# A change to a kernel

A Trainium2 kernel in Tile. Each change is traced through the code before it is run; then its result is given, and at the end why.

## The inputs

From the reference program:

~~~python
kernel_name = 'mk_decoder_preln_d4_seqx_r8_42da43'
~~~

The reference program's inputs, by name, type and shape:

~~~text
x: float32 [128, 64, 128]
ctx_1024: float32 [128, 64, 128]
mask_Bx1xSxS2_bf0: bool [128, 1, 64, 64]
L0_attn_Wq: float32 [128, 128]
L0_attn_Wk: float32 [128, 128]
L0_attn_Wv: float32 [128, 128]
L0_attn_Wo: float32 [128, 128]
L0_attn_bo: float32 [128]
L0_attn_Aq: float32 [16, 128]
L0_attn_Bq: float32 [128, 16]
L0_attn_Ak: float32 [16, 128]
L0_attn_Bk: float32 [128, 16]
L0_attn_Av: float32 [16, 128]
L0_attn_Bv: float32 [128, 16]
L0_attn_Ao: float32 [16, 128]
L0_attn_Bo: float32 [128, 16]
L0_xattn_w_q: float32 [128, 128]
L0_xattn_b_q: float32 [128]
L0_xattn_w_k: float32 [128, 128]
L0_xattn_b_k: float32 [128]
L0_xattn_w_v: float32 [128, 128]
L0_xattn_b_v: float32 [128]
L0_xattn_w_o: float32 [128, 128]
L0_xattn_b_o: float32 [128]
L0_ffn_gate_weight: float32 [64, 128]
L0_ffn_e_bias: float32 [64]
L0_ffn_w1: float32 [64, 64, 128]
L0_ffn_w2: float32 [64, 128, 64]
L0_ffn_w3: float32 [64, 64, 128]
L0_ffn_shared_gate: float32 [128, 128]
L0_ffn_shared_up: float32 [128, 128]
L0_ffn_shared_down: float32 [128, 128]
L1_attn_qkv_w: float32 [384, 128]
L1_attn_qkv_b: float32 [384]
L1_attn_proj_w: float32 [128, 128]
L1_attn_proj_b: float32 [128]
L1_attn_rel_pos_emb: float32 [255, 128]
L1_xattn_Wq: float32 [128, 128]
L1_xattn_bq: float32 [128]
L1_xattn_Wk: float32 [128, 128]
L1_xattn_bk: float32 [128]
L1_xattn_Wv: float32 [128, 128]
L1_xattn_bv: float32 [128]
L1_xattn_gamma: float32 [128]
L1_xattn_beta: float32 [128]
L1_ffn_w_gate: float32 [512, 128]
L1_ffn_w_up: float32 [512, 128]
L1_ffn_w_down: float32 [128, 512]
L2_attn_wq: float32 [128, 128]
L2_attn_wk: float32 [32, 128]
L2_attn_wv: float32 [32, 128]
L2_attn_wo: float32 [128, 128]
L2_xattn_wq: float32 [128, 128]
L2_xattn_wk: float32 [128, 128]
L2_xattn_wv: float32 [128, 128]
L2_xattn_wo: float32 [128, 128]
L2_xattn_bo: float32 [128]
L2_ffn_gate_w: float32 [16, 128]
L2_ffn_up_w: float32 [16, 512, 128]
L2_ffn_up_b: float32 [16, 512]
L2_ffn_gw: float32 [16, 512, 128]
L2_ffn_gb: float32 [16, 512]
L2_ffn_down_w: float32 [16, 128, 512]
L2_ffn_down_b: float32 [16, 128]
L2_ffn_sh_gate_w: float32 [256, 128]
L2_ffn_sh_up_w: float32 [256, 128]
L2_ffn_sh_down_w: float32 [128, 256]
L3_attn_Wq: float32 [128, 128]
L3_attn_bq: float32 [128]
L3_attn_Wk: float32 [8, 128]
L3_attn_Wv: float32 [8, 128]
L3_attn_bv: float32 [8]
L3_attn_Wo: float32 [128, 128]
L3_attn_bo: float32 [128]
L3_xattn_wq_w: float32 [128, 128]
L3_xattn_wq_b: float32 [128]
L3_xattn_wk_w: float32 [128, 128]
L3_xattn_wk_b: float32 [128]
L3_xattn_wv_w: float32 [128, 128]
L3_xattn_wv_b: float32 [128]
L3_xattn_wo_w: float32 [128, 128]
L3_xattn_wo_b: float32 [128]
L3_xattn_ln_g: float32 [128]
L3_xattn_ln_b: float32 [128]
L3_ffn_Wq: float32 [128, 128]
L3_ffn_Wk: float32 [128, 128]
L3_ffn_Wv: float32 [128, 128]
L3_ffn_Wo: float32 [128, 128]
L3_ffn_g1: float32 [128]
L3_ffn_b1: float32 [128]
L3_ffn_g2: float32 [128]
L3_ffn_b2: float32 [128]
L3_ffn_Wg: float32 [128, 8]
L3_ffn_W1: float32 [8, 128, 64]
L3_ffn_W2: float32 [8, 64, 128]
~~~

## The kernel

This version passes the check below. Parts that the changes do not touch are left out, as marked.

~~~python
from contextlib import ExitStack
import numpy as np
import concourse.bass as bass
import concourse.tile as tile
from concourse import mybir
F32 = mybir.dt.float32
BF16 = mybir.dt.bfloat16
I32 = mybir.dt.int32
U32 = mybir.dt.uint32
U8 = mybir.dt.uint8
AF = mybir.ActivationFunctionType
ALU = mybir.AluOpType
# ... lines 13 to 15 left out
P = 128
# ... lines 17 to 19 left out
G = 4
# ... lines 21 to 24 left out
RSQRT8 = float(np.float32(1.0) / np.float32(np.sqrt(8.0)))
# ... lines 26 to 47 left out
class Decoder:
    def __init__(self, ctx, tc, t, out, nt):
        self.tc, self.nc, self.t, self.out = tc, tc.nc, t, out
        self.nt, self.ng = nt, nt // G
# ... lines 52 to 63 left out
        self.causal = consts[:, 256:320]
# ... lines 65 to 89 left out
        nc.vector.tensor_copy(self.causalh, self.causal)
# ... lines 91 to 122 left out
    def three(self, rows, pool, name):
        nc = self.nc
        k, n = rows.shape
        with self.tc.tile_pool(name=f"{name}_t", bufs=1) as tp:
# ... lines 127 to 161 left out
    def norm_act(self, dst, src, stats):
# ... lines 163 to 167 left out
        for i in range(G):
            nc.scalar.activation(
                dst[:, i, :], src[:, i, :], AF.Identity, bias=nb[:, i : i + 1],
                scale=rs[:, i : i + 1],
            )
    def norm(self, dst, src, stats=None):
# ... lines 174 to 179 left out
    def turned(self, src, pool, tag, scale=None, bias=None, name="xT"):
# ... lines 181 to 183 left out
            nc.tensor.transpose(ps[:, i * P : (i + 1) * P], src[:, i, :], self.ident)
        dst = pool.tile([P, W], F32, tag=tag, name=name)
        if scale is None and bias is None:
            nc.scalar.copy(dst, ps)
        else:
            nc.scalar.activation(
                dst, ps, AF.Identity, bias=0.0 if bias is None else bias,
                scale=1.0 if scale is None else scale,
            )
        return dst
    def chain(self, name, subs, hooks=None, before=None, late=None, spare=None):
        nc, tc = self.nc, self.tc
        with ExitStack() as c:
            pool = lambda *a, **k: c.enter_context(tc.tile_pool(*a, **k))
            table = lambda: nc.scalar.preload_act_table_set("natural_log_exp_and_others")
            if before is None:
                tc.keep_in_program_order(table())
            c.enter_context(tc.manual_schedule())
            wp = pool(name=f"{name}_w", bufs=1)
            makers, subs = subs, []
            def setup():
                subs.extend(make(wp) for make in makers)
            if before is not None:
                before(setup)
                table()
            else:
                with tc.tile_pool(name=f"{name}_pw", bufs=2, space=PSUM) as self.pS:
                    setup()
            self.kept = 6 if name == "l1" else 5
            self.gp = pool(name=f"{name}_g", bufs=2)
            self.pS = pool(name=f"{name}_ps", bufs=4, space=PSUM)
            self.pT = pool(name=f"{name}_pt", bufs=1, space=PSUM)
            self.pO = pool(name=f"{name}_po", bufs=2, space=PSUM)
            ng = self.ng * len(subs)
            groups = [
                dict(subs[i // self.ng], n=i, g=i % self.ng) for i in range(ng)
            ]
            at = lambda i: groups[i] if 0 <= i < ng else None
            do = lambda f, i: f(groups[i]) if 0 <= i < ng else None
# ... lines 223 to 229 stand in the diff
            def feed(q):
                if q["n"] < self.ng:
                    q["fed"] = []
                    for i, table in enumerate(tables):
                        tag = ["am", "fed"][i]
                        add = self.gp.tile([P, 2 * G, S], F32, tag=tag, name=f"fed{i}")
                        add = add.rearrange("p (g a) k -> p g (a k)", g=G)
                        self.load_rows(add, table, q["g"], nc.scalar)
                        q["fed"].append(add)
            def fed(q):
                if q["n"] < self.ng:
                    xg = self.x[:, q["g"] * G : (q["g"] + 1) * G, :]
                    engine = nc.vector if q["n"] < 2 else nc.gpsimd
                    for add in q.pop("fed"):
                        engine.tensor_tensor(out=xg, in0=xg, in1=add, op=ALU.add)
            def once(f, i):
                if 0 <= i < ng and f.__name__ not in groups[i]:
                    groups[i][f.__name__] = True
                    f(groups[i])
            def hooked(half, u):
                for q in groups[max(0, (u - far) // 2) : u // 2 + 1]:
                    f = q.get("hooks", {}).get((half, u - 2 * q["n"]))
                    if f is not None:
                        f(q)
            for u in range(-10, max(nu + 6, nu + far - 1)):
                odd = u % 2
                e = u // 2
                now, then = unit(u), unit(u - 1)
                linear = now and now["kind"] == "linear"
                if odd:
                    if not linear:
                        once(self.normed, e + 3)
                else:
                    do(feed, e + 5)
                    do(fed, e + 4)
                    do(self.fetched, e + 3)
                    do(self.inner, e + 2)
                    if not linear:
                        once(self.measured, e + 3)
                hooked("a", u)
                if now:
                    self.weights(u, 0, now)
                if unit(u + 1):
                    self.maxima(u + 1, unit(u + 1))
                if then:
                    self.mix(u - 1, 1, then)
                    self.divide(u - 1, then)
                if now:
                    self.weights(u, 1, now)
                if odd:
                    do(self.finished, e - 1)
                    if linear:
                        once(self.normed, e + 3)
                    do(self.projected, e + 2)
                    do(self.biased, e + 2)
                else:
                    do(self.valued, e + 1)
                    do(self.turned_in, e + 2)
                    if linear:
                        once(self.measured, e + 3)
                hooked("b", u)
                if now:
# ... lines 292 to 298 stand in the diff
                        once(self.normed, e + 3)
                hooked("c", u)
                if spare is not None and u >= nu + 4:
                    spare(u - nu - 4)
    def place(self):
        return self.pS.tile([P, 512], F32, tag="ps", name="ps")
    def fetched(self, q):
        g = q["g"]
        if q["source"] == "ctx":
            q["srcT"] = self.gp.tile([P, W], F32, tag="cT", name="cT", bufs=3)
            self.nc.sync.dma_start(out=q["srcT"], in_=self.t["ctxT"][:, g * W : (g + 1) * W])
        if q["kind"] == "linear":
            q["um"] = self.gp.tile([P, 2 * G, S], U8, tag="um", name="um", bufs=3)
            for i in range(2):
                self.nc.sync.dma_start(
                    out=q["um"][i * S : (i + 1) * S],
                    in_=self.t["maskT"][:, g * 2 * G : (g + 1) * 2 * G, :],
                )
    def measured(self, q):
        g = q["g"]
        q["stats"] = self.stats(self.x[:, g * G : (g + 1) * G, :])
    def normed(self, q):
        g = q["g"]
        q["xn"] = self.gp.tile([P, G, P], F32, tag="xn", name="xn", bufs=self.kept)
        norm = self.norm_act if q.get("norm") == "act" else self.norm
        norm(q["xn"], self.x[:, g * G : (g + 1) * G, :], q["stats"])
        q["inner"] = q["xn"]
        if q.get("affine") is not None:
            q["stats"] = self.stats(q["xn"])
    def inner(self, q):
        if q.get("affine") is not None:
            q["inner"] = self.gp.tile([P, G, P], F32, tag="xi", name="xi", bufs=1)
            self.norm(q["inner"], q["xn"], q["stats"])
    def biased(self, q):
        if q.get("bo") is not None:
            g = q["g"]
            xg = self.x[:, g * G : (g + 1) * G, :]
            self.nc.gpsimd.tensor_tensor(out=xg, in0=xg, in1=bc(q["bo"], 1, G), op=ALU.add)
    def turned_in(self, q):
        ps = self.place()
# ... lines 339 to 343 left out
        if q.get("affine") is not None:
            scale, bias = q["affine"]
            self.nc.scalar.activation(q["xT"], ps, AF.Identity, bias=bias, scale=scale)
# ... lines 347 to 350 left out
    def projected(self, q):
        nc = self.nc
        linear = q["kind"] == "linear"
        kx, qx = self.kx[q["n"] % 2], self.qx[q["n"] % 2]
        for k, src, bias, scale in (
            ("k", q["srcT"], q.get("bk"), 1.0),
            ("q", q["xT"], q.get("bq"), q["scale"] if q.get("mask") == "bias" else 1.0),
        ):
# ... lines 359 to 361 left out
            if bias is None:
                nc.scalar.activation(dst, ps, AF.Copy, scale=scale)
            else:
                nc.scalar.activation(dst, ps, AF.Identity, bias=bias, scale=scale)
            q[f"{k}T"] = dst
        q["kx"], q["qx"] = kx, qx
        if not linear:
# ... lines 369 to 375 left out
    def valued(self, q):
# ... lines 377 to 380 left out
        bv3 = q.get("bv3")
# ... lines 382 to 397 left out
        if q["kind"] == "guarded":
# ... lines 399 to 409 left out
        if q["kind"] == "linear":
# ... lines 411 to 414 left out
    def maxima(self, u, q):
        if q["kind"] == "linear":
            return
        nc = self.nc
        mask = q.get("mask")
# ... lines 420 to 422 left out
        for r in range(4):
            f = slice((r % 2) * 64, (r % 2) * 64 + 64)
            if mask == "causal":
# ... lines 426 to 429 left out
        for i in range(2):
            for s in range(2):
                for r in range(4):
                    f = slice(r * 32, (r + 1) * 32)
                    k = slice(t0 + i * P + s * S, t0 + i * P + (s + 1) * S)
                    nc.tensor.matmul(
                        ps[r][s * S : (s + 1) * S, i * 256 : (i + 1) * 256],
                        lhsT=qT[f, k], rhs=kx[f, :, k],
                        start=mask != "causal", stop=mask != "causal" or i == 1,
                    )
        m = self.sm.tile([P, 2, 4, 4], F32, name="m")
        for r in range(4):
            if mask == "bias":
# ... lines 443 to 460 left out
    def turn_maxima(self, u, q):
        if q["kind"] == "linear":
# ... lines 463 to 471 left out
    def weights(self, u, i, q):
        nc = self.nc
        mask, scale = q.get("mask"), q["scale"]
# ... lines 475 to 477 left out
        softmax = q["kind"] != "linear"
        for a in range(2):
            f = slice(a * 64, (a + 1) * 64)
            if mask == "causal":
# ... lines 482 to 485 left out
        if mask == "bias":
# ... lines 487 to 498 left out
        for s in range(2):
            for o in range(2):
                for a in range(2):
                    f = slice(a * 64, (a + 1) * 64)
                    k = slice(t0 + s * S, t0 + (s + 1) * S)
                    nc.tensor.matmul(
# ... lines 505 to 508 left out
                        start=s == 0 and mask is None,
                        stop=s == 1 and not softmax,
                    )
        if softmax:
# ... lines 513 to 522 left out
        if not softmax:
# ... lines 524 to 529 left out
            nc.vector.scalar_tensor_tensor(
                out=pa, in0=s0[:, 0:4], scalar=scale, in1=am, op0=ALU.mult, op1=ALU.add,
            )
            nc.scalar.activation(pb, s0[:, 4:8], AF.Copy, scale=scale)
# ... lines 534 to 537 left out
        nc.scalar.activation(p, s0, AF.Exp, scale=1.0 if mask == "bias" else scale)
        if q["kind"] == "guarded":
            nc.vector.tensor_scalar_max(p, p, 0.0)
    def mix(self, u, i, q):
# ... lines 542 to 556 left out
        if q["kind"] == "linear":
# ... lines 558 to 565 left out
    def divide(self, u, q):
# ... lines 567 to 573 left out
        if q["kind"] == "linear":
# ... lines 575 to 577 left out
        nc.scalar.activation(r, den, AF.Ln, bias=self.tiny if q["kind"] == "guarded" else 0.0)
        nc.scalar.activation(r, r, AF.Exp, scale=-1.0)
# ... lines 580 to 587 left out
    def finished(self, q):
# ... lines 589 to 593 left out
        bo3 = q.get("bo3")
        py = self.place().rearrange("p (i d) -> p i d", d=P)
# ... lines 596 to 627 left out
    def l0_attn(self, wp):
# ... lines 629 to 631 left out
        w = self.qkvo(["L0_attn_WqT", "L0_attn_WkT", "L0_attn_WvT", "L0_attn_WoT"], wp)
        lora = wp.tile([16, 8, P], F32, tag="small", name="lora")
        a, b = lora[:, 0:4, :], lora[:, 4:8, :]
        nc.sync.dma_start(out=a, in_=self.t["lora_A"])
        nc.sync.dma_start(out=b, in_=self.t["lora_BT"])
        for i, k in enumerate("qkvo"):
            ps = self.place()[:, 0:P]
            nc.tensor.matmul(ps, lhsT=a[:, i, :], rhs=b[:, i, :], start=True, stop=True)
            nc.vector.scalar_tensor_tensor(
                out=w[k], in0=ps, scalar=1.0 / 16, in1=w[k], op0=ALU.mult, op1=ALU.add
            )
        for g in range(3, self.ng):
            self.load_x(g)
        self.rel = {}
        def load(q):
            for i, k in enumerate(("rel", "rel_r")):
                if q["g"] == 2 + 4 * i:
                    rel = wp.tile([H, 8, P], F32, tag="small", name=f"{k}_sb")
                    q["rel"] = rel.rearrange("h a (b d) -> h (a b) d", d=HD)[:, 0:127, :]
                    nc.gpsimd.dma_start(out=q["rel"], in_=self.t[k])
        def table(q):
            for i, k in enumerate(("rel", "rel_r")):
                if q["g"] == 2 + 4 * i:
                    q["tab"] = wp.tile([H, 127], F32, name=f"{k}_tab")
                    nc.vector.tensor_reduce(q["tab"], q["rel"], AX.X, ALU.add)
                    self.rel[k] = self.dram.tile([H, S * 127], F32, name=f"{k}_scratch")
        def spread(q):
            for i, k in enumerate(("rel", "rel_r")):
                if q["g"] == 2 + 4 * i:
                    nc.gpsimd.dma_start(
                        out=self.rel[k].rearrange("h (t u) -> h t u", u=127), in_=bc(q["tab"], 1, S)
                    )
        return dict(
            hooks={("c", 2): load, ("c", 4): table, ("c", 5): spread},
            w=w, source="self", finish=self.add_to_x, bo=self.output_bias("L0_attn_bo", wp), scale=RSQRT8,
            kind="softmax",
        )
    def l0_xattn(self, wp):
        w = self.qkvo(["L0_xattn_w_q", "L0_xattn_w_k", "L0_xattn_w_v", "L0_xattn_w_o"], wp)
        v = self.vec
# ... lines 672 to 678 stand in the diff
        w = self.qkvo(["L1_attn_WqT", "L1_attn_WkT", "L1_attn_WvT", "L1_attn_projT"], wp)
        v = self.vec
        self.biasm = wp.tile([P, H, S], F32, name="biasm")
        both = wp.tile([P, H, S], BF16, name="bias_hm")
        low = wp.tile([P, H, S], BF16, name="bias_l")
        self.bias_t = both, low
        with self.tc.tile_pool(name="l1_bias", bufs=1) as bp:
            self.l1_biases(bp)
        bqs = wp.tile([P, 1], F32, name="bqs")
        nc.vector.tensor_scalar_mul(bqs, v["L1_attn_bq"], RSQRT8)
# ... lines 689 to 695 stand in the diff
        both, low = self.bias_t
        bias_t = pool.tile([P, H, S], F32, name="bias_t")
        for k, dst, causal in (
            ("rel", self.biasm, self.causal), ("rel_r", bias_t, self.causal_t)
        ):
            scratch = self.rel[k]
            view = scratch[:, 63 : 63 + S * 126].rearrange("h (t v) -> t h v", v=126)[:, :, 0:S]
            for s in range(2):
                nc.sync.dma_start(out=dst[s * S : (s + 1) * S], in_=view)
            nc.vector.tensor_tensor(out=dst, in0=dst, in1=bc(causal, 1, H), op=ALU.add)
        top = pool.tile([P, H, S], BF16, name="bias_h")
        nc.vector.tensor_copy(top, bias_t)
        nc.vector.tensor_copy(both[0:S], top[0:S])
        nc.vector.tensor_tensor(out=bias_t, in0=bias_t, in1=top, op=ALU.subtract)
        nc.vector.tensor_copy(top, bias_t)
        nc.vector.tensor_copy(both[S:P], top[S:P])
        nc.vector.tensor_tensor(out=bias_t, in0=bias_t, in1=top, op=ALU.subtract)
        nc.vector.tensor_copy(low, bias_t)
    def normed_add(self, q, gamma, beta):
        nc, g, z = self.nc, q["g"], q["z"]
        norm = self.norm_act if q.get("norm") == "act" else self.norm
        norm(z, z, q["z_stats"])
        nc.gpsimd.tensor_tensor(out=z, in0=z, in1=bc(gamma, 1, G), op=ALU.mult)
        nc.gpsimd.tensor_tensor(out=z, in0=z, in1=bc(beta, 1, G), op=ALU.add)
        xg = self.x[:, g * G : (g + 1) * G, :]
        nc.gpsimd.tensor_tensor(out=xg, in0=xg, in1=z, op=ALU.add)
    def l1_xattn(self, wp):
        nc = self.nc
        w = self.qkvo(["L1_xattn_WqT", "L1_xattn_WkT", "L1_xattn_WvT"], wp)
        heads = self.dram.tile([self.nt * 2, H, S * HD], F32, name="l1x_heads")
        rows = heads.rearrange("s h (r d) -> (s h r) d", d=P)
        def load(q):
            g = q["g"]
            q["z"] = self.zp.tile([P, G, P], F32, tag="z", name="z")
            nc.scalar.dma_start(
                out=q["z"], in_=rows[g * W : (g + 1) * W, :].rearrange("(t p) d -> p t d", p=P)
            )
        def add(q):
            nc.gpsimd.tensor_tensor(out=q["z"], in0=q["z"], in1=q["xn"], op=ALU.add)
        def measure(q):
            q["z_stats"] = self.stats(q["z"])
        def last(q):
            self.normed_add(q, self.spread["L1_xattn_gamma"], self.spread["L1_xattn_beta"])
        def finish(q, cxT):
            g = q["g"]
            zh = self.zh[q["n"] % 2]
            for r in range(2):
                ps = self.place().rearrange("p (d q) -> p d q", d=4)
                for d in range(4):
                    cols = self.consts[:, 4 * r + d : 4 * r + d + P : 4]
                    for i in range(G):
                        nc.tensor.matmul(
                            ps[i * 32 : (i + 1) * 32, d, :], lhsT=cols,
                            rhs=cxT[:, i * P : (i + 1) * P], start=True, stop=True,
                        )
                nc.scalar.copy(zh[:, :, 4 * r : 4 * r + 4], ps.rearrange("h d q -> h q d"))
            for i in range(G):
                k = 2 * (g * G + i)
                nc.scalar.dma_start(
                    out=heads[k : k + 2].rearrange("s h n -> h s n"),
                    in_=zh[i * 32 : (i + 1) * 32 : 2].rearrange("h (s q) d -> h s (q d)", s=2),
                )
        return dict(
# ... lines 759 to 765 stand in the diff
        return dict(
            w=w, source="self", finish=self.add_to_x, mask="causal", scale=RSQRT8, kind="softmax"
        )
    def l2_xattn(self, wp):
        w = self.qkvo(["L2_xattn_wqT", "L2_xattn_wkT", "L2_xattn_wvT", "L2_xattn_woT"], wp)
        return dict(
            w=w, source="ctx", finish=self.add_to_x, bo=self.output_bias("L2_xattn_bo", wp), scale=RSQRT8,
            kind="softmax",
        )
    def l3_attn(self, wp):
        w = self.qkvo(["L3_attn_WqT", "L3_attn_WkT", "L3_attn_WvT", "L3_attn_WoT"], wp)
        return dict(
            w=w, source="self", finish=self.add_to_x, bq=self.vec["L3_attn_bq"],
            bo=self.output_bias("L3_attn_bo", wp, w, self.vec["L3_attn_bv"]),
            scale=RSQRT8, kind="softmax",
        )
    def l3_xattn(self, wp):
        nc = self.nc
        w = self.qkvo(["L3_xattn_wqT", "L3_xattn_wkT", "L3_xattn_wvT", "L3_xattn_woT"], wp)
        def finish(q, y):
            z = q["z"] = self.zp.tile([P, G, P], F32, tag="z", name="z")
            nc.vector.tensor_tensor(out=z, in0=y, in1=q["xn"], op=ALU.add)
            q["z_stats"] = self.stats(z)
        def last(q):
            self.normed_add(q, self.spread["L3_xattn_ln_g"], self.spread["L3_xattn_ln_b"])
        dk = float(np.float32(np.sqrt(np.float16(8.0))) + np.float32(1e-8))
        return dict(
            w=w, source="ctx", finish=finish, bq=self.vec["L3_xattn_wq_b"],
            bk=self.vec["L3_xattn_wk_b"], bv3=self.row3["L3_xattn_wv_b"],
            bo3=self.row3["L3_xattn_wo_b"], scale=1.0 / dk, kind="linear",
            hooks={("b", 4): last},
        )
    def l3_inner(self, wp):
        w = self.qkvo(["L3_ffn_Wq", "L3_ffn_Wk", "L3_ffn_Wv", "L3_ffn_Wo"], wp)
        def finish(q, y):
            xo = self.zp.tile([P, G, P], F32, tag="xo", name="xo")
            self.nc.vector.tensor_tensor(out=xo, in0=y, in1=q["xn"], op=ALU.add)
            self.nc.sync.dma_start(out=self.x1[q["g"]], in_=xo)
        return dict(
            w=w, source="self", finish=finish, scale=RSQRT8, kind="softmax",
# ... lines 806 to 853 left out
    def l1_ffn(self):
# ... lines 855 to 857 left out
        with ExitStack() as c:
# ... lines 859 to 871 left out
            for g in range(self.ng):
                xg = self.x[:, g * G : (g + 1) * G, :]
                xn = sp.tile([P, G, P], F32, tag="xn", name="xn")
                self.norm(xn, xg)
# ... lines 876 to 886 left out
                for i in range(G):
# ... lines 888 to 893 left out
                    nc.scalar.activation(h[:, 0, :], pg, AF.Silu, scale=cg[:, i : i + 1])
# ... lines 895 to 918 left out
    def l3(self, before):
        nc, tc = self.nc, self.tc
        E, NC = 8, 4
        v = self.vec
        self.x1 = self.dram.tile([self.ng, P, G, P], F32, name="x1")
# ... lines 924 to 926 left out
        with ExitStack() as c:
# ... lines 928 to 940 left out
            for g in range(self.ng):
# ... lines 942 to 946 left out
                self.norm(xn, xo)
# ... lines 948 to 966 left out
                py = pY.tile([P, G, P], F32, tag="py", name="py")
# ... lines 968 to 1019 left out
    def l0_l1(self):
        nc, tc, nt = self.nc, self.tc, self.nt
        E, F = 64, 64
        rows_n = self.dram.tile([nt * P + P, P + E + 1], F32, name="l0_rows_n")
        tables = [self.dram.tile([nt * P + P, P], F32, name=f"l0_rows_y{i}") for i in range(2)]
        turned = self.dram.tile([self.ng, P, W], F32, name="l0_turned")
        with ExitStack() as c:
# ... lines 1027 to 1030 left out
            with tc.tile_pool(name="l0f_a", bufs=2) as ap:
                hooks, late = self.l0_ahead(E, sel, rows_n, tables, turned, ap)
# ... lines 1033 to 1044 left out
                            break
                self.chain("l0", [self.l0_attn, self.l0_xattn], hooks, late=late, spare=spare)
            def before(setup):
                self.l0_experts(sel, idx, rows_n, tables, turned, w, E, F, setup)
                self.tables = tables
            self.zp = pool(name="l1x_z", bufs=2)
            zh = sel.rearrange("p t e -> p (t e)").bitcast(F32)
            self.zh = [zh[:, i * W * 2 : (i + 1) * W * 2] for i in range(2)]
            self.zh = [z.rearrange("p (q d) -> p q d", d=HD) for z in self.zh]
            self.chain("l1", [self.l1_attn, self.l1_xattn], before=before)
    def l0_ahead(self, E, sel, rows_n, tables, turned, pool):
        nc, nt = self.nc, self.nt
        NG = 8
        eb = pool.tile([P, E], F32, name="eb", bufs=1)
        nc.sync.dma_start(out=eb, in_=self.t["L0_ffn_e_bias"].partition_broadcast(P))
        order = pool.tile([P, 8, 8], F32, name="order", bufs=1)
        nc.vector.tensor_scalar(
            out=order, in0=self.lower8, scalar1=1.0, scalar2=-0.5, op0=ALU.mult, op1=ALU.add
        )
        minus = pool.tile([P, 1], F32, name="minus", bufs=1)
        nc.vector.memset(minus, -1.0)
        z = pool.tile([P, P + E + 1], F32, name="zeros", bufs=1)
        nc.vector.memset(z, 0.0)
        nc.sync.dma_start(out=rows_n[nt * P :, :], in_=z)
        for table in tables:
            nc.sync.dma_start(out=table[nt * P :, :], in_=z[:, 0:P])
        def put(q, ps):
            q["ex"] = pool.tile([P, G, E], F32, tag="ex", name="ex")
            nc.scalar.activation(
                q["ex"], ps.rearrange("p (t e) -> p t e", e=E), AF.Exp, scale=-1.0
            )
            g = q["g"]
            for table in tables:
                nc.sync.dma_start(
                    out=table[g * W : (g + 1) * W, :].rearrange("(t p) d -> p t d", p=P),
                    in_=bc(z[:, 0:P], 1, G),
                )
        op = lambda o, a, b, f: nc.gpsimd.tensor_tensor(out=o, in0=a, in1=b, op=f)
        def plus_one(q):
            nc.vector.tensor_scalar(
# ... lines 1085 to 1091 stand in the diff
            s, ex = q["sr"][:, :, 0:E], q["ex"]
            op(ex, ex, s, ALU.mult)
            nc.gpsimd.tensor_scalar(
# ... lines 1095 to 1101 stand in the diff
            op(q["two"][:, :, 0:4], v[:, :, 0:4], v[:, :, 4:8], ALU.add)
# ... lines 1103 to 1109 stand in the diff
            op(two[:, :, 4:6], h4[:, :, 0:2], h4[:, :, 2:4], ALU.add)
            op(two[:, :, 6], h2[:, :, 0], h2[:, :, 1], ALU.add)
        def groups(q):
            q["gs"] = pool.tile([P, G * NG], F32, tag="gs", name="gs")
            nc.vector.tensor_reduce(q["gs"], q["two"], AX.X, ALU.max)
        def differ(q):
            v = q["gs"].rearrange("p (t n) -> p t n", n=NG)
            q["cmp"] = pool.tile([P, G, 8, 8], F32, tag="cmp", name="cmp")
            op(q["cmp"], bc(v, 2, 8), bc(v, 3, 8), ALU.subtract)
        def compared(q):
            nc.scalar.activation(q["cmp"], q["cmp"], AF.Sign)
        def ordered(q):
            op(q["cmp"], q["cmp"], bc(order, 1, G), ALU.add)
        def signs(q):
            nc.scalar.activation(q["cmp"], q["cmp"], AF.Sign)
        def best(q):
            cmp = q["cmp"].rearrange("p t a b -> p (t a) b")
            for m in (4, 2, 1):
                op(cmp[:, :, 0:m], cmp[:, :, 0:m], cmp[:, :, m : 2 * m], ALU.add)
            gm = pool.tile([P, G * NG], F32, tag="gm", name="gm")
            nc.gpsimd.tensor_single_scalar(out=gm, in_=cmp[:, :, 0], scalar=0.0, op=ALU.is_lt)
            v = q["sfc"].rearrange("p t (n e) -> p (t n) e", e=8)
            op(v, v, bc(gm, 2, 8), ALU.mult)
        def choose(q):
            sfc = q["sfc"]
            rest = q["rest"] = pool.tile([P, G, E], F32, tag="rest", name="rest", bufs=2)
            for i in range(G):
                top = self.sm.tile([P, 8], F32, name="top8")
                nc.vector.max(out=top, in_=sfc[:, i, :])
                nc.vector.match_replace(
                    out=rest[:, i, :], in_to_replace=top, in_values=sfc[:, i, :], imm_value=-1e30
                )
        def mark(q):
            g = q["g"]
            nc.scalar.activation(
                sel[:, g * G : (g + 1) * G, :], q["rest"], AF.Relu, bias=minus, scale=-2e-30
            )
        def chosen(q):
            g = q["g"]
            nc.gpsimd.tensor_tensor(
                out=q["rest"], in0=q["sr"][:, :, 0:E], in1=sel[:, g * G : (g + 1) * G, :],
                op=ALU.mult,
            )
        def total(q):
            g = q["g"]
            sm = self.sm.tile([P, G], F32, name="wsum")
            nc.vector.tensor_reduce(sm, q["rest"], AX.X, ALU.add)
            nc.vector.tensor_scalar_add(sm, sm, 1e-20)
            nc.vector.reciprocal(sm, sm)
            nc.vector.tensor_scalar_mul(q["sr"][:, :, E], sm, 2.5)
            nc.scalar.dma_start(
                out=rows_n[g * W : (g + 1) * W, P:].rearrange("(t p) e -> p t e", p=P),
                in_=q["sr"],
            )
# ... lines 1164 to 1170 stand in the diff
            for keys in (parts, late)
        ]
    def shared(self, groups, turned, w, nsh, tiles):
        nc = self.nc
        wg, wu, wd = w
        items = [(g, k) for g in groups for k in range(nsh)]
        xT, sg = {}, {}
        def load(g):
            xT[g] = tiles("xT")
            nc.sync.dma_start(out=xT[g], in_=turned[g])
        load(items[0][0])
        for i in range(len(items) + 2):
            if i < len(items):
                g, k = items[i]
                if k == nsh - 1 and g + 1 in groups:
                    load(g + 1)
                ps = self.place()
                nc.tensor.matmul(
                    ps, lhsT=wg[:, k * P : (k + 1) * P], rhs=xT[g], start=True, stop=True
                )
                sg[g, k] = tiles("sg")
                nc.scalar.activation(sg[g, k], ps, AF.Silu)
                yield
            if 0 < i <= len(items):
                g, k = items[i - 1]
                ps = self.place()
                nc.tensor.matmul(
                    ps, lhsT=wu[:, k * P : (k + 1) * P], rhs=xT[g], start=True, stop=True
                )
                nc.vector.tensor_tensor(out=sg[g, k], in0=ps, in1=sg[g, k], op=ALU.mult)
                yield
            if i > 1 and items[i - 2][1] == nsh - 1:
                g = items[i - 2][0]
                py = self.place().rearrange("p (t d) -> p t d", d=P)
                for t in range(G):
                    for k in range(nsh):
                        nc.tensor.matmul(
                            py[:, t, :], lhsT=sg[g, k][:, t * P : (t + 1) * P], rhs=wd[:, k, :],
                            start=k == 0, stop=k == nsh - 1,
                        )
                self.add_y(g, py)
# ... lines 1212 to 1262 left out
    def l0_experts(self, sel, idx, rows_n, tables, turned, w, E, F, setup):
        nc, tc = self.nc, self.tc
        B = 8
        with ExitStack() as c:
# ... lines 1267 to 1272 left out
            with ExitStack() as c1:
# ... lines 1274 to 1276 left out
                pC = c1.enter_context(tc.tile_pool(name="l0e_pc", bufs=2, space=PSUM))
# ... lines 1278 to 1293 left out
            def fetch(j):
                q = pairs[j]
                q["xe"] = []
                for k in range(2):
                    xe = sp.tile([P, P + E + 1], F32, tag=f"xe{k}", name=f"xe{k}", bufs=6)
                    self.gather(xe, rows_n, idx[:, 2 * j + k : 2 * j + k + 1])
                    q["xe"].append(xe)
            def turn(j):
                q = pairs[j]
                px = pX.tile([P, 2, P], F32, tag="px", name="px")
                for k in range(2):
                    nc.tensor.transpose(px[:, k, :], q["xe"][k][:, 0:P], self.ident)
# ... lines 1306 to 1320 left out
            def result(j):
                q = pairs[j]
                w2 = weights[2 * j // B][2]
                py = pY.tile([P, 2, 512], F32, tag="py", name="py")[:, :, 0:P]
# ... lines 1325 to 1330 left out
                for k in range(2):
                    e, xe = 2 * j + k, q["xe"][k]
                    y = sp.tile([P, P], F32, tag=f"y{k}", name=f"y{k}")
                    nc.vector.tensor_scalar(
                        out=y, in0=py[:, k, :], scalar1=xe[:, P + e : P + e + 1],
                        scalar2=xe[:, P + E : P + E + 1], op0=ALU.mult, op1=ALU.mult,
                    )
                    self.scatter_add(tables[k], y, idx[:, e : e + 1])
            do = lambda f, j: f(j) if 0 <= j < n else None
            steps = self.shared(range(11, self.ng), turned, w, 1, tiles)
            for j in range(-5, n + 2):
                do(fetch, j + 3)
                do(find, j + 5)
                do(turn, j + 1)
                do(result, j - 1)
                next(steps, None)
                do(hidden, j)
                if j == n // 2:
                    setup()
                if j % (B // 2) == 1:
                    do(lambda j: load(j // (B // 2)), j + B // 2 - 1)
            for _ in steps:
                pass
    def l2_l3(self):
        nc, tc, nt = self.nc, self.tc, self.nt
        E = 16
# ... lines 1357 to 1360 left out
        turned = self.dram.tile([self.ng, P, W], F32, name="l2_turned")
        with ExitStack() as c:
# ... lines 1363 to 1366 left out
            with tc.tile_pool(name="l2f_a", bufs=2) as ap:
# ... lines 1368 to 1380 left out
                hooks = dict(zip([("c", 3), ("b", 4), ("b", 5), ("b", 6)], steps, strict=True))
                late = dict(zip([("c", 3), ("b", 4), ("c", 4), ("b", 5)], steps, strict=True))
                self.chain("l2", [self.l2_attn, self.l2_xattn], hooks, late=late)
# ... lines 1384 to 1387 left out
    def ahead(self, gate, ne, put, rows_n, turned, pool):
# ... lines 1389 to 1394 left out
        def norm(q):
            g = q["g"]
            q["fn"] = pool.tile([P, G, P], F32, tag="fn", name="fn", bufs=1)
# ... lines 1398 to 1404 left out
                nc.tensor.transpose(ps[:, i * P : (i + 1) * P], q["fn"][:, i, :], self.ident)
# ... lines 1406 to 1417 left out
        return measure, norm, turn, score
    def l2_places(self, sc, idx, cap, nb, E, cp, tp, pC, pR):
# ... lines 1420 to 1484 left out
        above = self.tile_ranks(ranks[0], range(E), pC, "big")
# ... lines 1486 to 1489 left out
        before = pC.tile([P, n], F32, tag="cnt", name="lvl_before")
        nc.tensor.matmul(before, lhsT=self.tiles_before, rhs=last, start=True, stop=True)
# ... lines 1492 to 1531 left out
        def finding(e, sp):
            h = here(e, sp)
            for i in range(2):
                for b in range(0, nb, 3):
                    find(e, h, i, b, min(3, nb - b), sp)
                    yield
        return finding
    def tile_ranks(self, mask, experts, pool, tag):
        n = len(experts)
        ps = pool.tile([P, n // 2, P], F32, tag=tag, name="tile_ranks")
        for k, e in enumerate(experts):
            self.nc.tensor.matmul(
                ps[k % 2 * S : (k % 2 + 1) * S, k // 2, :], lhsT=mask[:, :, e], rhs=self.upto,
# ... lines 1545 to 1558 left out
    def l2_experts(self, sc, idx, rows_n, tables, turned, cap, nb, E, setup):
# ... lines 1560 to 1563 left out
        with ExitStack() as c:
# ... lines 1565 to 1570 left out
                out=rows_n[:, P : P + E].rearrange("(t p) e -> p t e", p=P), in_=sc
            )
            gb = cp.tile([P, E, NC], F32, name="gb")
            nc.sync.dma_start(out=gb, in_=self.t["L2_ffn_gb"])
            ub = cp.tile([P, E, NC], F32, name="ub")
            nc.sync.dma_start(out=ub, in_=self.t["L2_ffn_up_b"])
            db = cp.tile([P, E], F32, name="db")
            nc.sync.dma_start(out=db, in_=self.t["L2_ffn_down_bT"])
            wsg = cp.tile([P, 2 * P], F32, name="wsg")
            nc.sync.dma_start(out=wsg, in_=self.t["L2_ffn_sgT"])
            wsu = cp.tile([P, 2 * P], F32, name="wsu")
            nc.sync.dma_start(out=wsu, in_=self.t["L2_ffn_suT"])
            wsd = cp.tile([P, 2, P], F32, name="wsd")
            nc.sync.dma_start(out=wsd, in_=self.t["L2_ffn_sdT"])
            weights = {}
            def load(e):
                wg = wp.tile([P, F], F32, tag="wg", name="wg")
                nc.sync.dma_start(out=wg, in_=self.t["L2_ffn_gwT"][e])
                wu = wp.tile([P, F], F32, tag="wu", name="wu")
                nc.sync.dma_start(out=wu, in_=self.t["L2_ffn_upT"][e])
                wd = wp.tile([P, NC, P], F32, tag="wd", name="wd")
                nc.sync.dma_start(out=wd, in_=self.t["L2_ffn_downT"][e])
                weights[e] = wg, wu, wd
            load(0)
            with ExitStack() as c1:
                tp = c1.enter_context(tc.tile_pool(name="l2e_t", bufs=1))
                pC = c1.enter_context(tc.tile_pool(name="l2e_pc", bufs=1, space=PSUM))
                finding = self.l2_places(sc, idx, cap, nb, E, cp, tp, pC, pR)
            sp = pool(name="l2e_s", bufs=2)
            for _ in finding(0, sp):
                pass
            self.pS = pool(name="l2e_ps", bufs=2, space=PSUM)
            pG = pool(name="l2e_pg", bufs=2, space=PSUM)
            pU = pool(name="l2e_pu", bufs=2, space=PSUM)
            pY = pool(name="l2e_py", bufs=1, space=PSUM)
            tiles = lambda tag: sp.tile(
                [P, W], F32, tag=f"s_{tag}", name=f"s_{tag}", bufs={"xT": 2, "sg": 4}[tag]
            )
            n = E * nb // HB
            steps = [dict(e=g * HB // nb, b=g * HB % nb) for g in range(n)]
# ... lines 1611 to 1617 stand in the diff
                px = self.place().rearrange("p (k t) -> p k t", t=P)
                for k in range(HB):
                    nc.tensor.transpose(px[:, k, :], q["xe"][k][:, 0:P], self.ident)
                q["xT"] = sp.tile([P, HB, P], F32, tag="xT", name="xT")
                nc.scalar.copy(q["xT"], px)
            def hidden(q):
                e = q["e"]
                wg, wu, wd = weights[e]
                hT = q["hT"] = sp.tile([P, NC, HB, P], F32, tag="hT", name="hT", bufs=1)
                for f in range(NC):
                    pg = pG.tile([P, HB, P], F32, tag="pg", name="pg")
                    nc.tensor.matmul(
                        pg, lhsT=wg[:, f * P : (f + 1) * P], rhs=q["xT"], start=True, stop=True
                    )
                    pu = pU.tile([P, HB, P], F32, tag="pu", name="pu")
                    nc.tensor.matmul(
                        pu, lhsT=wu[:, f * P : (f + 1) * P], rhs=q["xT"], start=True, stop=True
                    )
                    sg = sp.tile([P, HB, P], F32, tag="sg", name="sg")
                    nc.scalar.activation(sg, pg, AF.Silu, bias=gb[:, e, f : f + 1])
                    nc.vector.scalar_tensor_tensor(
                        out=hT[:, f, :, :], in0=pu, scalar=ub[:, e, f : f + 1], in1=sg,
                        op0=ALU.add, op1=ALU.mult,
                    )
            def result(q):
                wd = weights[q["e"]][2]
                ps = self.place()
                for f in range(NC):
                    nc.tensor.matmul(
                        ps, lhsT=wd[:, f, :], rhs=q["hT"][:, f, :, :],
                        start=f == 0, stop=f == NC - 1,
                    )
                q["yT"] = sp.tile([P, HB * P], F32, tag="yT", name="yT", bufs=1)
                nc.scalar.activation(
                    q["yT"], ps, AF.Identity, bias=db[:, q["e"] : q["e"] + 1]
                )
            def back(q):
                e = q["e"]
                py = pY.tile([P, HB, P], F32, tag="py", name="py")
                for k in range(HB):
                    nc.tensor.transpose(py[:, k, :], q["yT"][:, k * P : (k + 1) * P], self.ident)
                for k in range(HB):
                    y = sp.tile([P, P], F32, tag=f"y{k}", name=f"y{k}", bufs=1)
                    nc.vector.tensor_scalar_mul(y, py[:, k, :], q["xe"][k][:, P + e : P + e + 1])
                    self.scatter_add(tables[k % 2], y, idx[:, e, q["b"] + k : q["b"] + k + 1])
            do = lambda f, g: f(steps[g]) if 0 <= g < n else None
# ... lines 1664 to 1674 stand in the diff
                do(result, g - 1)
                next(search, None)
                do(hidden, g)
# ... lines 1678 to 1684 stand in the diff
                    setup()
            for _ in shared:
                pass
ORDER = ["l0_l1", "l1_ffn", "l2_l3"]
def constants():
    c = np.zeros((P, 972), np.float32)
    r, k = np.arange(P), np.arange(S)
    c[:, 0:128] = np.eye(P)
    c[:, 128:256] = r[:, None] < r[None, :]
    c[:, 256:320] = np.where(r[:, None] % S >= k[None, :], 0.0, NEG)
    c[:, 320:384] = np.where(r[:, None] % S <= k[None, :], 0.0, NEG)
    head = 2 * np.arange(2)[None, :, None] + (r // S)[:, None, None]
    c[:, 384:448] = (np.arange(32)[None, None, :] // 8 == head).reshape(P, 64)
    c[:, 448:512] = (np.arange(8)[None, :] < np.arange(8)[:, None]).reshape(1, 64)
    c[:, 512:640] = r[None, :]
    c[:, 640:704] = 8192 - 128 * np.arange(64)[None, :]
    c[:, 704] = r + 1
    c[:, 705] = r + 8193
    c[:, 706:834] = r[:, None] % 16 == r[None, :] % 16
    c[:, 834:842] = r[:, None] + 128 * np.arange(8)[None, :]
    c[:, 842] = 128 * (r % S)
    c[:, 843] = 1
    c[:, 844:972] = r[:, None] % S == r[None, :] % S
    h = np.zeros((P, 768), np.float32)
    part = (r % S < 24)[:, None] & (r[:, None] % 8 == np.arange(8)[None, :])
    h[:, 0:512] = -np.repeat(part.astype(np.float32), S, axis=1)
    h[:, 512:640] = r[:, None] <= r[None, :]
    h[:, 640:768] = (r[:, None] // S == r[None, :] // S) & (r[:, None] < r[None, :])
    return c, h
def lay_out(inputs):
    i = {k: np.asarray(v) for k, v in inputs.items()}
    o = {}
    mixed = lambda a: a.reshape(-1, 4, 4, HD).transpose(0, 1, 3, 2).reshape(-1, P)
    apart = lambda a: a.reshape(-1, H // 2, 2, HD).transpose(0, 2, 1, 3).reshape(-1, P)
    o["x"] = i["x"].reshape(-1, P)
    o["ctxT"] = i["ctx_1024"].reshape(-1, P).T
    o["maskT"] = i["mask_Bx1xSxS2_bf0"].reshape(-1, S, S).transpose(2, 0, 1)
    o["consts"], o["consts_h"] = constants()
    qkv_w, qkv_b = i["L1_attn_qkv_w"], i["L1_attn_qkv_b"]
    i["L1_attn_bq"], i["L1_attn_bk"], i["L1_attn_bv"] = qkv_b.reshape(3, P)
# ... lines 1725 to 1787 left out
def kernel(**inputs):
# ... lines 1789 to 1793 left out
    t = {
        k[3:]: nc.dram_tensor(k, v.shape, mybir.dt.from_np(v.dtype), kind="ExternalInput").ap()
        for k, v in arrays.items()
    }
    out = nc.dram_tensor("out", arrays["in_x"].shape, F32, kind="ExternalOutput").ap()
# ... lines 1799 to 1804 left out
~~~

## The check

Each version is built for the chip and then run in the instruction-level simulator with its race detector on. The run must end, and the outputs must be finite and agree with the reference within bounds. A version can fail by a data race, a semaphore race, a deadlock, NaN or inf, wrong values, a read of memory that it has not written, or a refusal by the build. The simulator fills memory that was never written with NaN and refuses most reads of bytes that still belong to an earlier tile. Tile gives a tile its slot at its first write; tiles of one tag take their slots in the order in which the code first writes them, while other ready work may be reordered; a deadlock over slots is found when the kernel is built.

## Change 1, to the kernel above

~~~diff
--- before.py
+++ after.py
@@ -223,7 +223,7 @@
             unit = lambda u: at(u // 2)
             nu = 2 * ng
             for i, q in enumerate(groups[-self.ng :]):
-                own = late if late and i >= self.ng - 2 else hooks
+                own = late if late and i >= self.ng - 4 else hooks
                 q["hooks"] = {**q.get("hooks", {}), **(own or {})}
             tables, self.tables = self.tables, []
             far = max([k[1] for q in groups for k in q.get("hooks", {})] + [5])
@@ -292,7 +292,7 @@
                     self.mix(u, 0, now)
                 if unit(u + 1):
                     self.turn_maxima(u + 1, unit(u + 1))
-                if now and not linear:
+                if now and now["kind"] == "softmax" and not now.get("early"):
                     if odd:
                         once(self.measured, e + 4)
                     else:
@@ -672,7 +672,7 @@
         return dict(
             w=w, source="ctx", finish=self.add_to_x, bq=v["L0_xattn_b_q"], bk=v["L0_xattn_b_k"],
             bo=self.output_bias("L0_xattn_b_o", wp, w, v["L0_xattn_b_v"]),
-            mask="causal", scale=RSQRT8, kind="softmax", norm="act",
+            mask="causal", scale=RSQRT8, kind="softmax", norm="act", early=True,
         )
     def l1_attn(self, wp):
         nc = self.nc
@@ -689,7 +689,7 @@
         return dict(
             w=w, source="self", finish=self.add_to_x, bq=bqs, bk=v["L1_attn_bk"],
             bo=self.output_bias("L1_attn_proj_b", wp, w, v["L1_attn_bv"]),
-            mask="bias", scale=RSQRT8, kind="softmax", norm="act",
+            mask="bias", scale=RSQRT8, kind="softmax", early=True,
         )
     def l1_biases(self, pool):
         nc = self.nc
@@ -759,7 +759,6 @@
             hooks={("b", 4): load, ("a", 5): add, ("b", 5): measure, ("b", 6): last},
             w=w, source="ctx", finish=finish, bq=self.vec["L1_xattn_bq"],
             bk=self.vec["L1_xattn_bk"], bv3=self.row3["L1_xattn_bv"], kind="guarded", scale=1.0,
-            norm="act",
         )
     def l2_attn(self, wp):
         w = self.qkvo(["L2_attn_wqT", "L2_attn_wkT", "L2_attn_wvT", "L2_attn_woT"], wp)
@@ -1085,7 +1084,7 @@
                 out=q["ex"], in0=q["ex"], scalar1=1.0, scalar2=1e37, op0=ALU.add, op1=ALU.min
             )
         def sigmoid(q):
-            sr = q["sr"] = pool.tile([P, G, E + 1], F32, tag="sr", name="sr", bufs=5)
+            sr = q["sr"] = pool.tile([P, G, E + 1], F32, tag="sr", name="sr", bufs=6)
             nc.scalar.activation(sr[:, :, 0:E], q["ex"], AF.Ln)
             nc.scalar.activation(sr[:, :, 0:E], sr[:, :, 0:E], AF.Exp, scale=-1.0)
         def biased(q):
@@ -1095,7 +1094,7 @@
                 out=ex, in0=ex, scalar1=-1.0, scalar2=2.0, op0=ALU.mult, op1=ALU.add
             )
             op(s, s, ex, ALU.mult)
-            q["sfc"] = pool.tile([P, G, E], F32, tag="sfc", name="sfc", bufs=3)
+            q["sfc"] = pool.tile([P, G, E], F32, tag="sfc", name="sfc", bufs=5)
             op(q["sfc"], s, bc(eb, 1, G), ALU.add)
             v = q["sfc"].rearrange("p t (n e) -> p (t n) e", e=8)
             q["two"] = pool.tile([P, G * NG, 7], F32, tag="two", name="two")
@@ -1103,7 +1102,7 @@
         def pairs(q):
             v = q["sfc"].rearrange("p t (n e) -> p (t n) e", e=8)
             two = q["two"]
-            h4 = pool.tile([P, G * NG, 4], F32, tag="h4", name="h4")
+            h4 = pool.tile([P, G * NG, 4], F32, tag="h4", name="h4", bufs=1)
             nc.vector.tensor_tensor(out=h4, in0=v[:, :, 0:4], in1=v[:, :, 4:8], op=ALU.max)
             h2 = pool.tile([P, G * NG, 2], F32, tag="h2", name="h2")
             nc.vector.tensor_tensor(out=h2, in0=h4[:, :, 0:2], in1=h4[:, :, 2:4], op=ALU.max)
@@ -1164,7 +1163,7 @@
         ahead = self.ahead("L0_ffn_gateT", E, put, rows_n, turned, pool)
         steps = [*ahead, plus_one, sigmoid, biased, pairs, groups, differ, compared, ordered, signs,
                  best, choose, mark, chosen, total]
-        parts = "c3 b4 b5 b6 c6 b7 b8 c8 b9 c9 b10 c10 b11 c11 c12 b13 c13 b14".split()
+        parts = "b5 b6 b7 b8 b9 a10 b10 b11 b12 c12 a13 b13 a14 b14 b15 a16 b16 b17".split()
         late = "c3 b4 c4 b5 c5 a6 b6 c6 a7 b7 c7 a8 b8 c8 a9 b9 c9 a10".split()
         return [
             {(k[0], int(k[1:])): f for k, f in zip(keys, steps, strict=True)}
@@ -1611,7 +1610,7 @@
             def fetch(q):
                 q["xe"] = []
                 for k in range(HB):
-                    xe = sp.tile([P, P + E], F32, tag=f"xe{k}", name=f"xe{k}", bufs=3)
+                    xe = sp.tile([P, P + E], F32, tag=f"xe{k}", name=f"xe{k}", bufs=5)
                     self.gather(xe, rows_n, idx[:, q["e"], q["b"] + k : q["b"] + k + 1])
                     q["xe"].append(xe)
             def turn(q):
@@ -1664,11 +1663,13 @@
             shared = self.shared(range(self.ng), turned, (wsg, wsu, wsd), 2, tiles)
             per = 2 * nb // HB
             search = iter(())
-            do(fetch, 0)
-            do(fetch, 1)
-            for g in range(-1, n + 2):
-                if (g + 1) % per == 0 and (g + 1) // per + 1 < E // 2:
-                    search = finding((g + 1) // per + 1, sp)
+            for g in range(3):
+                do(fetch, g)
+            for g in range(-2, n + 2):
+                if g >= 0:
+                    do(fetch, g + 3)
+                if (g + 2) % per == 0 and (g + 2) // per + 1 < E // 2:
+                    search = finding((g + 2) // per + 1, sp)
                 next(search, None)
                 do(turn, g + 1)
                 next(shared, None)
@@ -1678,7 +1679,6 @@
                 next(shared, None)
                 do(back, g - 1)
                 next(shared, None)
-                do(fetch, g + 2)
                 if g >= 0 and g % 2 == 1 and g // 2 + 1 < E:
                     load(g // 2 + 1)
                 if g == n // 2:
~~~

### Trace

**1. The diff, hunk by hunk.**
- `own`: the last four groups of a chain take `late`, formerly two.
- The early `measured`/`normed` block now runs only for `softmax` without `early`.
- `l0_xattn` gains `early=True`. `l1_attn` gains it and drops `norm="act"`. `l1_xattn` drops `norm="act"`.
- Pool tags: `sr` 5 to 6, `sfc` 3 to 5, `h4` 2 to 1.
- `parts`: 18 new keys for the early hook steps of L0; `late` is unchanged.
- L2 experts: `xe{k}` 3 to 5, fetch distance 3, and the search begins at g = -2.

**2. Key counts.** `steps` holds four from `ahead` plus 14, so 18. The new `parts` has b5 b6 b7 b8 b9 a10 b10 b11 b12 c12 a13 b13 a14 b14 b15 a16 b16 b17, also 18 and distinct, so `strict=True` holds. Within one group the order rises. `far` becomes 17. The loop ends at `nu + far - 2`, and the last group starts at `nu - 2`, so its offset 17 would be reached; its own `late` keys end at 10.

**3. Is x final when `measure` reads it?** `finished` runs for group n at odd u = 2n+3, before `hooked("b", u)`. The `late` measure is at c3 and the new one at b5. Both follow it.

**4. Early normalisation removed.** Does some group lose its statistics? For a non-linear `now`, `once(self.measured, e + 3)` runs at even u and `once(self.normed, e + 3)` at odd u, both ahead of `do(self.turned_in, e + 2)` at the next even u. With `now` None, `linear` is falsy and the same lines run. Each `xn` whose early call is removed is born later, so no more are live than before. `norm` in place of `norm_act` takes the same three arguments, and `norm(z, z, ...)` is already written for either. Closed.

**5. The seam between `parts` and `late`.** The constants (64 columns of tile offsets) suggest nt = 64 and ng = 16. Chain l0 then has groups 0 to 31, and `i >= 12` makes 28 to 31 late. The seam has the same form for any ng. Base time is 2n.
- Group 27 (parts, base 54): measure b59, norm b60, turn b61, score b62.
- Group 28 (late, base 56): measure c59, norm b60, turn c60, score b61.

`hooked("b", 60)` walks groups upward, so it calls `norm(27)`, then `norm(28)`. Then `hooked("c", 60)` calls `turn(28)`, and `hooked("b", 61)` calls `turn(27)`.

**6. What does that do to `fn`?** `ahead.norm` writes `q["fn"] = pool.tile([P, G, P], F32, tag="fn", name="fn", bufs=1)`: one slot. The reader is `nc.tensor.transpose(ps[...], q["fn"][:, i, :], self.ident)`. The `def turn` line falls in the omitted seven lines between. Those seven fit a norm call, a store of the rows, `def turn`, a `place()` and the `for`; the return of `measure, norm, turn, score` agrees. So the transpose belongs to `turn`.
- At b60, fn27 takes the only slot.
- The first write of fn28, also at b60, needs fn27 released, hence the transposes of `turn(27)`.
- Those are issued at b61, after `turn(28)` at c60 on the same TensorE queue.
- The transposes of `turn(28)` read fn28, which waits for the slot.

The cycle is: write of fn28, transposes of 27, transposes of 28 ahead of them in the queue, write of fn28. The Trainium skill, on the tensor engine, has matmuls starting and completing in program order, with only weight loads pulled ahead, so the chip cannot swap them.

**7. Could the builder reorder `turn(27)` forward?** The chain enters `c.enter_context(tc.manual_schedule())`, which points to emission in the written order. Whether other ready work might still be moved is not shown. That remains the main uncertainty.

**8. Was the seam safe before?** The old keys were c3 b4 b5 b6, with group 29 the last on `parts` (base 58): norm b62, turn b63. Group 30, late (base 60): norm b64. The slot was free. The new keys delay norm by two half-steps and the seam now overlaps. Among the `parts` groups themselves norm falls at 2n+6 and turn at 2n+7, before the next norm at 2n+8. Only the seam collides.

**9. Other tags at the seam.**
- `ex` (two): 26 lives b60–b62, 28 b61–b62, 27 from b62. At b62 group 26's `biased` is called before group 27's `score`. Fits.
- `two`: 26 and 28 are born at b62. 28 is released at a63 and 26 at b64, before 27's `biased`. Fits.
- `cmp`: at c64, 28 and 26 are live; at c66, 29 (ending at that step) and 27. Two suffice.
- `h4` (one): born and read inside `pairs`. Its two GpSimd adds delay the next writer and form no cycle.

**10. L2 fetch.** `fetch(g+3)` opens trip g, while `back(g-1)` closes use of g-1 later in it. Live tiles are g-1 to g+3, five, equal to `bufs=5`. Trip -1 turns step 0, fetched before the loop. In the last trips `do` rejects indices past n.

**11. L2 search.** Pair 1's indices are read by `fetch(per)` in trip per-3, ahead of that trip's searches. Trips -2 to per-4 give 2(per-1) calls against 2·ceil(nb/3) pieces. For nb = 8 that is 6 against 6, sufficient; for nb = 12, 10 against 8. The value of `nb` is left out, so this stays open for a smaller one.

**12. Space.** `sr` adds 1056 bytes per partition, `sfc` 2048, `h4` frees 512, and `xe` adds 2·4·144·4 = 4608. The totals cannot be formed from the printed lines.

**13. Weighing.** The single-slot `fn` at the b60 seam is met first and does not depend on engine speed. It should appear as a slot deadlock when the kernel is built. The search margin comes far later. The forecast is a deadlock, with doubt left for the omitted `turn` header and for how strictly the manual schedule holds order.

Verdict before the run: it deadlocks (chance of passing: 14 in 100).

### Result

The version deadlocked.

~~~text
DeadlockException: Deadlock detected!
Tile fn_12913 (needed by I-12917, InstActivation from kernel.py::169) is waiting for a slot of tag 'fn' (without tag= or offset=, a tile's tag is its name) of pool 'l0f_a' (bufs=1); all of that tag's slots are held by fn_12904.
Tile s_xT_13919 (needed by I-13920, InstDMACopy from kernel.py::1179) is waiting for a slot of tag 'cT' of pool 'l0_g' (bufs=3); all of that tag's slots are held by s_xT_13902, s_xT_13904, s_xT_13910.
If the tiles on a line above must be live at the same time, raise bufs= for their tag or give some of them another tag.
  line 1799, in kernel: with tile.TileContext(nc) as tc, ExitStack() as ctx:
~~~

## Trying a fix

Steps 5 and 6 found it: the refused tile `fn_12913` is the late group's `fn`, and `fn_12904`, holding the one slot of `l0f_a`, awaits the earlier group's later `turn`. The repair restores the seam's order; the `cT` line is likely a consequence.

~~~diff
--- before.py
+++ after.py
@@ -1164,5 +1164,5 @@
         steps = [*ahead, plus_one, sigmoid, biased, pairs, groups, differ, compared, ordered, signs,
                  best, choose, mark, chosen, total]
-        parts = "b5 b6 b7 b8 b9 a10 b10 b11 b12 c12 a13 b13 a14 b14 b15 a16 b16 b17".split()
+        parts = "b5 c5 b6 c6 b8 a9 b9 b11 b12 c12 a13 b13 a14 b14 b15 a16 b16 b17".split()
         late = "c3 b4 c4 b5 c5 a6 b6 c6 a7 b7 c7 a8 b8 c8 a9 b9 c9 a10".split()
         return [
~~~

With ng = 16, `turn(27)` precedes `norm(28)` in b60, and `score(27)` precedes `turn(28)` in c60. `ex26` ends at b61 before `ex28` starts. The earlier `sigmoid` and `biased` bring `sr` to six live tiles and `sfc` to five, exactly their `bufs`. No space is added. The risks are the left-out tiles and the L2 search margin. Chance of passing: 70 in 100.

The patched version passed the check.

The patched version passes, so the new `parts` cures the fault. At the seam `turn(27)` now comes before `norm(28)`, and `score(27)` before `turn(28)`. Nothing ran on a chip. The run does not prove any hunk alone, nor that each of the six moved keys was needed. One clause written before the run needs correcting: the earlier `sigmoid` and `biased` do not raise the peaks. With ng = 16 the refused keys already called for six live `sr` and five live `sfc` at u = 64. The patch gives up distance: `score` follows `turn` in the same half-step. Changing the `late` keys would be another place to mend.

## Why change 1 failed

The rule comes from the code and the message: the write of a tile that needs an occupied slot waits for the readers of the tile in it, so those readers must not wait, by data or by queue order, for that write or for anything that waits for it. Before the change the last `parts` group, with base b, ran norm at b+4 and turn at b+5, and the first `late` norm came at b+6, so the slot was free. The blocked Activation queue, in the manually scheduled order, likely closes the ring as well.

On a chip. The build stops while the instructions are being ordered, so no program exists and nothing reaches a chip.

The trace in hindsight. The forecast of a deadlock was right, by the real cause. Steps 5 and 6 decided it. One detail is false and harmless: step 9 gives `h4` two GpSimd adds, but of the two adds in `pairs` only `op(two[:, :, 4:6], ...)` reads `h4`; the other reads `h2`. The result settles step 7's doubt: no reordering rescued the order. Step 6 placed the transposes in `turn` by inference from left-out lines; the message names no transpose, but it and the passing patch fit that reading. Group numbers 27 and 28 rest on an assumed ng of 16, but the seam arithmetic holds for any base. The trace did not mention that the waiting write sits on the Activation queue. Step 11's search margin and step 12's space stand unchanged in the patched version, which passed, so neither was a fault in this check.

To carry over. When hook timings change or the seam between two timing tables moves, lay out the last group of one table and the first of the other on absolute steps. For each tag, count the slots. Where the newer group's write needs the older group's slot, check that the older tile's last reader is not queued behind that write or behind anything that waits for it.
